# A change to a kernel

A Trainium2 kernel in raw Bass. Each change is traced through the code before it is run; then its result is given, and at the end why.

## The inputs

From the reference program:

~~~python
kernel_name = 'mk_macaron_d1_jaxref_r4_932f1e'
_drawn_inputs = setup_inputs
def setup_inputs(seed: int=0):
    np.random.seed(seed)
    _w = jnp.asarray
    def _L0_attn_setup():
        import jax, jax.numpy as jnp
        from jax import lax
        import numpy as np
        INPUT_DIM, STATE_DIM, CONV_K, EXPAND = (256, 16, 4, 2)
        INNER = INPUT_DIM * EXPAND
        BATCH, SEQ = (2, 512)
        key = jax.random.key(seed)
        ks = jax.random.split(key, 6)
        x = jax.random.normal(ks[0], (BATCH, SEQ, INPUT_DIM), jnp.float32)
        W_in = jax.random.normal(ks[1], (2 * INNER, INPUT_DIM), jnp.float32) * 0.02
        conv_w = jax.random.normal(ks[2], (INNER, 1, CONV_K), jnp.float32) * 0.1
        conv_b = jnp.zeros((INNER,), jnp.float32)
        A_log = jax.random.normal(ks[3], (INNER, STATE_DIM), jnp.float32)
        D = jnp.ones((INNER,), jnp.float32)
        W_out = jax.random.normal(ks[4], (INPUT_DIM, INNER), jnp.float32) * 0.02
        return {'x': x, 'W_in': W_in, 'conv_w': conv_w, 'conv_b': conv_b, 'A_log': A_log, 'D': D, 'W_out': W_out}
    _L0_attn_in = _L0_attn_setup()
    def _L0_ffn_setup():
        import jax, jax.numpy as jnp
        import numpy as np
        SINKHORN_ITERS = 8
        TEMPERATURE = 1.0
        EPS = 1e-06
        def sinkhorn(t):
            t = jnp.log(jnp.clip(t, EPS)) / TEMPERATURE
            for _ in range(SINKHORN_ITERS):
                t = t - jax.nn.logsumexp(t, axis=-2, keepdims=True)
                t = t - jax.nn.logsumexp(t, axis=-1, keepdims=True)
            return jnp.exp(t)
        key = jax.random.key(seed)
        k1, k2, k3 = jax.random.split(key, 3)
        B, N, D, E = (4, 1024, 256, 8)
        x = jax.random.normal(k1, (B, N, D), dtype=jnp.float32)
        gate_w = jax.random.normal(k2, (D, E), dtype=jnp.float32) * D ** (-0.5)
        experts = jax.random.normal(k3, (E, D, D), dtype=jnp.float32) * D ** (-0.5)
        return {'x': x, 'gate_w': gate_w, 'experts': experts}
    _L0_ffn_in = _L0_ffn_setup()
    _d = {'L0_attn_x': _L0_attn_in['x'], 'L0_attn_W_in': _L0_attn_in['W_in'], 'L0_attn_conv_w': _L0_attn_in['conv_w'], 'L0_attn_conv_b': _L0_attn_in['conv_b'], 'L0_attn_A_log': _L0_attn_in['A_log'], 'L0_attn_D': _L0_attn_in['D'], 'L0_attn_W_out': _L0_attn_in['W_out'], 'L0_ffn_gate_w': _L0_ffn_in['gate_w'], 'L0_ffn_experts': _L0_ffn_in['experts']}
    _x0 = _d['L0_attn_x']
    _d['L0_attn_x'] = jax.random.normal(jax.random.fold_in(jax.random.key(seed), 1), (8, 2048, 256), dtype=_x0.dtype)
    del _x0
    return _d
def setup_inputs(seed=0):
    import zlib
    import numpy as np
    out = dict(_drawn_inputs(seed))
    spreads = {'L0_attn_conv_b': (0.0, 0.1), 'L0_attn_D': (1.0, 0.592)}
    factors = {'L0_attn_A_log': 7.58}
    for name, (base, spread) in spreads.items():
        noise = np.random.default_rng([zlib.crc32(name.encode()), seed]).standard_normal(out[name].shape)
        drawn = base * np.exp(spread * noise) if base else spread * noise
        out[name] = jnp.asarray(drawn.astype(out[name].dtype))
    for name, factor in factors.items():
        out[name] = (out[name] * factor).astype(out[name].dtype)
    return out
~~~

## The kernel

This version passes the check below. Parts that the changes do not touch are left out, as marked.

~~~python
from contextlib import ExitStack
import numpy as np
import concourse.bass as bass
from concourse import mybir
ALU = mybir.AluOpType
ACT = mybir.ActivationFunctionType
F32 = mybir.dt.float32
BF16 = mybir.dt.bfloat16
I32 = mybir.dt.int32
U32 = mybir.dt.uint32
AX = mybir.AxisListType
P = 128
NB = 8
NT = 2048
D = 256
KD = D // P
T = NT // P
E = 8
DENSE = NB - 1
M = NT // E
NH = M // P
SL = E * NH
R = NB * E
# ... lines 24 to 27 left out
N = 16
KC = 4
CH = 512
C = NT // CH
# ... lines 32 to 37 left out
def constants(nc, g, w, ctx):
    def sb(name, shape, dt=F32):
        return ctx.enter_context(nc.sbuf_tensor(name, shape, dt))
    g.ident = sb("ident", [P, P])
    g.ones = sb("ones", [P, P])
# ... lines 43 to 56 left out
    g.passed_dve, g.passed_pool, g.passed_sp = (
        ctx.enter_context(nc.semaphore(n)) for n in ("passed_dve", "passed_pool", "passed_sp"))
    g.loaded, g.gate_loaded = (ctx.enter_context(nc.semaphore(n)) for n in ("weights_loaded", "gate_loaded"))
    with ExitStack() as c2:
        zrow = c2.enter_context(nc.sbuf_tensor("zero_row", [E, D], F32))
        zeroed = ctx.enter_context(nc.semaphore("zeroed"))
        a_loaded = ctx.enter_context(nc.semaphore("a_log_loaded"))
        a_exp = ctx.enter_context(nc.semaphore("a_exp_done"))
        zero_stored = ctx.enter_context(nc.semaphore("zero_rows_stored"))
        block = c2.enter_context(nc.Block())
        @block.gpsimd
        def _(pool):
# ... lines 69 to 72 left out
            nc.gpsimd.affine_select(out=g.ident[:], in_=g.ident[:], compare_op=ALU.not_equal, fill=1.0,
                                    base=0, pattern=[[-1, P]], channel_multiplier=1)
# ... lines 75 to 96 left out
def route(nc, g, x, tag, last=None):
    x_in = x.rearrange("b (p t) d -> b p t d", t=T)
    xn_out = g.normed.rearrange("(b p t) d -> b p t d", p=P, t=T)
    with ExitStack() as ctx:
        held = nc.snapshot_sems()
        rows = ctx.enter_context(nc.sbuf_tensor(f"gate_rows_{tag}", [P, NT // 2], F32))
        with ExitStack() as c1:
            gates_stage(nc, g, x_in, xn_out, rows, tag, last, c1)
        with ExitStack() as c1:
            top_stage(nc, g, rows, tag, last, c1)
        nc.clear_and_free_semaphores(nc.allocated_since(held))
        nc.all_engine_barrier()
def gates_stage(nc, g, x_in, xn_out, rows, tag, last, ctx):
    def sb(name, shape, dt=F32):
        return ctx.enter_context(nc.sbuf_tensor(f"{name}_{tag}", shape, dt))
    def sem(name):
        return nc.alloc_semaphore(f"{name}_{tag}")
# ... lines 114 to 118 left out
    H = 2
    HB = NB // H
    Q = 4
    Z = 2 * Q * 2
    GROUPS = NB * G2 // Q
# ... lines 124 to 130 stand in the diff
    scale = sb("row_scale", [P, 2, Q, 2, H, HB])
    eps = sb("eps", [P, 1])
    WIDTH = HB * E
    wide = sb("wide_gate", [P, KD, 2 * WIDTH - E])
    logit_rows = sb("logit_rows", [P, H * CH])
    turned = [sb(f"turned{i}", [P, KD, 2, P]) for i in range(NU)]
    ps_turn = [ctx.enter_context(nc.psum_tensor(f"ps_turn{i}_{tag}", [P, CH], F32)) for i in range(NP)]
    ps_logit = [ctx.enter_context(nc.psum_tensor(f"ps_logit{h}_{tag}", [P, CH], F32)) for h in range(H)]
    first_in = [sem(f"first_in{i}") for i in range(PARTS)]
    row_in = [sem(f"row_in{u}") for u in range(U)]
    row_out = [sem(f"row_out{u}") for u in range(U)]
    probs = sb("probs", [P, 2, Q, 2, H, HB, E])
    r = sb("token_scale", [P, 2, Q, 2, H, HB])
# ... lines 144 to 161 stand in the diff
    normed_act, normed_dve, turns_done, turned_copied, logits_done, rows_copied, logits_turned, scaled = (
        sem(n) for n in ("normed_act", "normed_dve", "turns_done", "turned_copied", "logits_done", "logit_rows_copied",
                         "logits_turned", "logits_scaled"))
    block = ctx.enter_context(nc.Block())
# ... lines 166 to 173 left out
    def of_tokens(tile, h):
        return tile[:].rearrange("p o q k h b -> p (o q k) h b")[:, :, h, :]
    def of_probs(tile, h):
        return tile[:].rearrange("p o q k h b e -> p (o q k) h (b e)")[:, :, h, :]
# ... lines 178 to 186 stand in the diff
            sp.dma_start(rows_[0][:, i * TP:(i + 1) * TP, :], x_in[0][:, i * TP:(i + 1) * TP, :]).then_inc(first_in[i], 16)
        for b in range(1, U):
            sp.dma_start(rows_[b][:], x_in[b]).then_inc(row_in[b], 16)
# ... lines 190 to 224 left out
    def _(dve):
        def scales(b):
            dve.wait_ge(std_done, b + 1)
            if last:
                nc.vector.reciprocal(scale[:, :, :, :, b // HB, b % HB],
                                     std[b % 2][:].rearrange("p (k q o) -> p o q k", k=2, o=2)).then_inc(shift_done, 2)
# ... lines 231 to 237 stand in the diff
        def normalise(b, t):
            if t == T - ON_DVE:
                dve.wait_ge(shift_done, 2 * (b + 1))
                dve.wait_ge(turns_done, (b + 1) * G2)
            nc.vector.tensor_scalar(rows_[b % U][:, t, :], rows_[b % U][:, t, :], rstd[b % 2][:, t:t + 1],
                                    shift[b % 2][:, t:t + 1], ALU.mult, ALU.add).then_inc(normed_dve, 1)
        nc.vector.memset(eps[:], LN_EPS).then_inc(eps_set, 1)
        for h in range(H):
            nc.vector.memset(of_tokens(r, h), 1.0).then_inc(r_done[h], 1)
# ... lines 247 to 250 left out
        for k in range(KD):
            nc.vector.scalar_tensor_tensor(wide[:, k, WIDTH - E:WIDTH], ps_turn[NP - 1][:, 0:E], -1.0 / D, g.gate_w[:, k, :],
                                           ALU.mult, ALU.add).then_inc(wide_set, 1)
        for b in range(NB):
            for t in range(T):
# ... lines 256 to 262 stand in the diff
                if b and t >= T - ON_DVE and not last:
                    normalise(b - 1, t)
                if b == HB + 1 and t == 0:
                    dve.wait_ge(logits_done, GROUPS // H)
                    nc.vector.tensor_copy(logit_rows[:, 0:CH], ps_logit[0][:]).then_inc(rows_copied, 1)
            dve.wait_ge(stats_done, (b + 1) * T)
# ... lines 269 to 276 stand in the diff
            dve.wait_ge(logits_turned, (o + 1) * 2 * H)
            nc.vector.tensor_tensor(probs[:, o].rearrange("p q k h b e -> p (q k h b) e"),
                                    ps_turn[o][:].rearrange("p (n e) -> p n e", e=E),
                                    scale[:, o].rearrange("p q k h b -> p (q k h b)").unsqueeze(2)
                                    .to_broadcast([P, CH // E, E]), ALU.mult).then_inc(scaled, 1)
# ... lines 282 to 314 stand in the diff
        for o in range(2):
            nc.vector.tensor_tensor(gates[:, o].rearrange("p q k h b e -> p (q k h b) e"),
                                    scaled_p[:, o].rearrange("p q k h b e -> p (q k h b) e"),
                                    r[:, o].rearrange("p q k h b -> p (q k h b)").unsqueeze(2)
                                    .to_broadcast([P, CH // E, E]), ALU.mult).then_inc(gates_done, 1)
        for i in range(0, T // 4, 2):
            copy_rows(nc.vector.tensor_copy, dve, i)
        for o in range(2 if last else 0):
            for k in range(2):
                nc.vector.scalar_tensor_tensor(
                    last.dense_gate[:].rearrange("p (k q o) e -> p o k q e", k=2, o=2)[:, o, k],
                    gates[:, o, :, k, DENSE // HB, DENSE % HB, :], 0.5,
                    scale[:, o, :, k, DENSE // HB, DENSE % HB].unsqueeze(2).to_broadcast([P, Q, E]), ALU.mult, ALU.mult)
    @block.scalar
    def _(act):
        def copy(b, i):
            m = b * G2 + i
            act.wait_ge(turns_done, m + 1)
            act.wait_ge(logits_done, count(m // Q - NU // Q + 1))
# ... lines 334 to 341 stand in the diff
                act.wait_ge(turns_done, (b + 1) * G2)
            nc.scalar.activation(rows_[b % U][:, t, :], rows_[b % U][:, t, :], ACT.Identity,
                                 bias=shift[b % 2][:, t:t + 1], scale=rstd[b % 2][:, t:t + 1]).then_inc(normed_act, 1)
        act.wait_ge(eps_set, 1)
        for b in range(NB):
            for i in range(G2):
# ... lines 348 to 350 left out
                if b and i >= Q and not last:
                    for t in range((i - Q) * 2, (i - Q + 1) * 2):
# ... lines 353 to 355 left out
        nc.scalar.copy(logit_rows[:, CH:2 * CH], ps_logit[1][:]).then_inc(rows_copied, 1)
# ... lines 357 to 361 left out
    def _(pe):
# ... lines 363 to 376 left out
        def logits(n):
            b, half = n // 2, n % 2
            pe.wait_ge(turned_copied, (n + 1) * Q)
            if n == 0:
                pe.wait_ge(wide_set, 1 + KD)
            first = WIDTH - E - b % HB * E
            for k in range(KD):
                for q in range(Q):
                    mm = nc.tensor.matmul(ps_logit[b // HB][q * WIDTH:(q + 1) * WIDTH, half * 2 * P:(half + 1) * 2 * P],
                                          wide[:, k, first:first + WIDTH],
                                          turned_at(n * Q + q)[:, k, :, :].rearrange("p t n -> p (t n)"),
                                          start=(b % HB == 0 and k == 0 and half == 0),
                                          stop=(b % HB == HB - 1 and k == KD - 1 and half == 1))
            mm.then_inc(logits_done, 1)
        pe.wait_ge(g.gate_loaded, 16)
        for k in range(KD):
            mm = nc.tensor.matmul(ps_turn[NP - 1][:, 0:E], g.ones[:], g.gate_w[:, k, :], start=(k == 0), stop=(k == KD - 1))
        mm.then_inc(summed, 1)
        for n in range(GROUPS + 1):
            if n < GROUPS:
                for q in range(Q):
                    transpose(n // 2, n % 2 * Q + q)
            if n:
                logits(n - 1)
        pe.wait_ge(rows_copied, 2)
        for o in range(2):
            for k in range(2):
                for h in range(H):
                    at = h * CH + (k * 2 + o) * P
                    nc.tensor.transpose(ps_turn[o][:].rearrange("p (q k h n) -> p q k h n", k=2, h=H, n=WIDTH)[:, :, k, h, :],
                                        logit_rows[:, at:at + P], g.ident[:]).then_inc(logits_turned, 1)
# ... lines 408 to 425 stand in the diff
                    sums_of_experts(0, i + 1)
        pe.wait_ge(gates_done, 2)
        for t in range(T // 2):
            nc.tensor.transpose(ps_rows[t // 2][:, t % 2 * P:(t % 2 + 1) * P],
                                gates[:, t % 2, t // 2].rearrange("p k h b e -> p (k h b e)"), g.ident[:]).then_inc(rows_turned, 1)
def top_stage(nc, g, rows, tag, last, ctx):
    def sb(name, shape, dt=F32):
        return ctx.enter_context(nc.sbuf_tensor(f"{name}_{tag}", shape, dt))
    def sem(name):
        return nc.alloc_semaphore(f"{name}_{tag}")
# ... lines 436 to 442 left out
    ps_half = ctx.enter_context(nc.psum_tensor(f"ps_half_{tag}", [P, 2 * NH * P], F32))
# ... lines 444 to 447 left out
        sem(n) for n in ("half_turned", "half_copied", "mirrored", "merge_step"))
    token_f = sb("token_f", [P, R, NH])
    ps_t = ctx.enter_context(nc.psum_tensor(f"ps_t_{tag}", [P, CH], F32))
    ps_v = ctx.enter_context(nc.psum_tensor(f"ps_v_{tag}", [P, CH], F32))
    maxed, indexed, replaced, idx_conv, moved, tok_copied, gate_copied = (
        sem(n) for n in ("maxed", "indexed", "replaced", "idx_converted", "slots_turned",
                         "tokens_copied", "gates_copied2"))
# ... lines 455 to 468 stand in the diff
        nc.gpsimd.memset(mirror[:], 0.0).then_inc(mirror_made, 1)
        pool.wait_ge(mirror_made, 1)
        nc.gpsimd.affine_select(out=mirror[:], in_=mirror[:], compare_op=ALU.not_equal, fill=1.0,
                                base=1 - P, pattern=[[1, P]], channel_multiplier=1).then_inc(mirror_made, 1)
        if last:
            nc.gpsimd.iota(last.own_key[:], [[1, E], [E * P, NH]], base=E, channel_multiplier=E,
                           allow_small_or_imprecise_dtypes=True)
            nc.gpsimd.tensor_scalar(centre[0][:], g.ident[:], 1.0 / D, None, ALU.subtract).then_inc(centre_made, 1)
            nc.gpsimd.tensor_scalar(centre[1][:], g.ones[:], -1.0 / D, None, ALU.mult).then_inc(centre_made, 1)
    @block.sync
    def _(sp):
# ... lines 480 to 487 stand in the diff
            s = slice(8 * k, 8 * k + 8)
            if k:
                dve.wait_ge(replaced, k)
# ... lines 491 to 514 left out
        def index_shift(ab, eq, gp, one, two, filler):
            after(ab, gp)
            a = step_of(nc.vector.tensor_tensor(one, buf_gap, buf_above, ALU.mult))
# ... lines 518 to 527 left out
        ab = step_of(nc.vector.tensor_tensor(buf_above, yv, xv, ALU.is_gt))
        eq = step_of(nc.vector.tensor_tensor(buf_equal, yv, xv, ALU.is_equal))
        after(moved_i)
        gp = step_of(nc.vector.tensor_tensor(buf_gap, yi, xi, ALU.subtract))
        high = step_of(nc.vector.tensor_tensor(merged_v[0][:], xv, yv, ALU.max))
        shift, _ = index_shift(ab, eq, gp, swap[:], other[:], lambda: 0)
# ... lines 534 to 540 left out
        ab = step_of(nc.vector.tensor_tensor(pairs(above, 0), pairs(merged_v[0], 1), pairs(merged_v[0], 0), ALU.is_gt))
        for n in range(1, M.bit_length()):
# ... lines 543 to 547 left out
            eq = step_of(nc.vector.tensor_tensor(buf_equal, pairs(v, 1), pairs(v, 0), ALU.is_equal))
            after(high_i, low_i)
            gp = step_of(nc.vector.tensor_tensor(buf_gap, pairs(i, 1), pairs(i, 0), ALU.subtract))
            high = step_of(nc.vector.tensor_tensor(pairs(v2, 0), pairs(v, 0), pairs(v, 1), ALU.max))
            shift, low = index_shift(ab, eq, gp, one, two, lambda: step_of(
                nc.vector.tensor_tensor(pairs(v2, 1), pairs(v, 0), pairs(v, 1), ALU.min)))
            if d > 1:
                after(high, low)
                d = d // 2
                ab = step_of(nc.vector.tensor_tensor(pairs(above, 0), pairs(v2, 1), pairs(v2, 0), ALU.is_gt))
# ... lines 558 to 570 left out
    def _(act):
# ... lines 572 to 574 left out
        def copy_dense(t):
            if t >= NS:
                act.wait_ge(dense_out[t % NS], t // NS * 16)
# ... lines 578 to 668 left out
        mm = nc.tensor.matmul(bank[:, at:at + T], k.at_part[i % k.NU][:, q % k.GQ, :], k.at_tile[:, q, :],
                              start=(q % NH == 0), stop=(q % NH == NH - 1))
# ... lines 671 to 689 left out
def mixer(nc, g, x, ctx):
    def sb(name, shape, dt=F32):
        return ctx.enter_context(nc.sbuf_tensor(name, shape, dt))
    def sem(name):
        return nc.alloc_semaphore(name)
    def ps(name):
        return ctx.enter_context(nc.psum_tensor(name, [P, CH], F32))
    TH = T // 2
    NF, NC = 3, 4
    NS, NX, NY, NOUT = 6, 3, 2, 2
# ... lines 700 to 702 left out
    FILL, READ, PICK = FFN, FFN + 7, FFN - 0
    SET = 35
    EARLY = (J * N - READ + 1) // 2 - 1
# ... lines 706 to 739 left out
    stats = sb("m_stats", [P, T, 6])
    moments = sb("m_moments", [P, T, 2])
    rstd = sb("m_rstd", [P, T])
    shift = sb("m_shift", [P, T])
    eps = sb("m_eps", [P, 1])
    ps_states = ctx.enter_context(nc.psum_tensor("ps_states", [P, NT], F32))
    ps_sum = [ps_states[:, c * CH:(c + 1) * CH] for c in range(C)]
# ... lines 747 to 757 left out
        sem(n) for n in ("res_done", "res_copied", "res_gated", "xc_done", "soft_step", "soft_done", "drive_done"))
# ... lines 759 to 762 left out
    pick_turned, pick_copied, expert_done, routed_scaled = (
        sem(n) for n in ("pick_turned", "pick_copied", "expert_done", "routed_scaled"))
# ... lines 765 to 775 left out
    stats_done, moments_done, log_done, rstd_done, shift_done, normed, x1_turned, x1t_copied = (
        sem(n) for n in ("m_stats_done", "m_moments_done", "m_log_var_done", "m_rstd_done", "m_shift_done",
                         "m_normed", "x1_turned", "x1t_copied"))
# ... lines 779 to 877 left out
    def _(sp):
        def load_expert(nb, e):
            sp.wait_ge(expert_done, count(nb * SL + (e - 2) * NH + NH if e >= 2 else nb * SL))
# ... lines 881 to 930 left out
    def _(pool):
# ... lines 932 to 954 left out
        def add_x(nb, i):
            pool.wait_ge(back_in[i], nb * 16 * TH)
            pool.sem_inc(g.passed_pool, 1)
            nc.gpsimd.dma_start(out=x1[:, i * TH:(i + 1) * TH, :],
                                in_=x_v[bass.ds(nb, 1), :, i * TH:(i + 1) * TH, :].rearrange("a p t d -> p (a t) d"),
                                accum_op=ALU.add).then_inc(x_in[i], 16)
        def add_result(b, i):
# ... lines 962 to 966 left out
            nc.gpsimd.dma_start(out=x2_v[bass.ds(b, 1), :, 2 * i:2 * i + 2, :].rearrange("a p t d -> p (a t) d"),
                                in_=rows_out[i % NOUT][:], accum_op=ALU.add).then_inc(x2_added[i % NOUT], 16)
        def add_first_units(i):
# ... lines 970 to 973 left out
            nc.gpsimd.dma_start(out=x2_v[END, :, i * TH:(i + 1) * TH, :], in_=x1[:, i * TH:(i + 1) * TH, :],
                                accum_op=ALU.add).then_inc(end_added[i], 16)
        def add_last_unit(i):
# ... lines 977 to 979 left out
            nc.gpsimd.dma_start(out=x2_v[END, :, 4 * i:4 * i + 4, :],
                                in_=delta[i // 2][:, i % 2 * 4 * D:(i % 2 + 1) * 4 * D].rearrange("p (t d) -> p t d", t=4),
                                accum_op=ALU.add).then_inc(end_out, 16)
        def add_step(b, j):
            pool.wait_ge(soft_done, b * J + j + 1)
            pool.sem_inc(g.passed_pool, 1)
            nc.gpsimd.dma_start(out=delta[j % 2][:], in_=xc_now[j], accum_op=ALU.add).then_inc(step_added[j % 2], 16)
# ... lines 987 to 1039 left out
    def _(dve):
# ... lines 1041 to 1065 left out
        def gate(b, j):
# ... lines 1067 to 1073 left out
            for c in range(C if last else 0):
                dve.wait_ge(end_summed, c + 1)
                s = slice(c * CH, (c + 1) * CH)
                nc.vector.tensor_tensor(gate_of[j][:, s], ps_sum[c][:], gate_of[j][:, s], ALU.mult).then_inc(gated, 1)
# ... lines 1078 to 1089 left out
        def body(b, first, more, last):
            if not last:
                set_rows(b + 1)
            for j in range(J):
                for n in range(N):
# ... lines 1095 to 1098 left out
                    nc.vector.tensor_tensor_scan(state[held(q)][:], state[held(q)][:], drive[j % 2][:], 0.0,
                                                 ALU.mult, ALU.add).then_inc(state_ready, 1)
# ... lines 1101 to 1124 left out
        nc.vector.memset(eps[:], LN_EPS).then_inc(setup, 1)
# ... lines 1126 to 1129 left out
        def join(p):
# ... lines 1131 to 1136 left out
            nc.vector.tensor_tensor(rows, rows, state[BROUGHT + i][:, at:at + 2 * D], ALU.add).then_inc(x1_joined, 2)
        def measure_pair(p):
            dve.wait_ge(x1_joined, 2 * p + 2)
            for t in (2 * p, 2 * p + 1):
                nc.vector.bn_stats(stats[:, t, :], x1[:, t, :]).then_inc(stats_done, 1)
# ... lines 1142 to 1165 left out
        nc.vector.tensor_tensor(delta[0][:], delta[0][:], xc_now[0], ALU.add).then_inc(early_step, 1)
# ... lines 1167 to 1170 left out
    def _(act):
        def read_bank(nb, s):
            act.wait_ge(pick_turned, nb * SL + min(s + 1, SL))
            act.wait_ge(expert_done, nb * SL + s)
# ... lines 1175 to 1179 left out
            if s:
                act.wait_ge(routed_out[(s - 1) % NY], (nb * (SL // NY) + (s - 1) // NY) * 16)
                nc.scalar.activation(routed[(s - 1) % NY][:], ps_rows[0][:, CH - D:CH], ACT.Identity,
                                     scale=gate_now[:, s - 1:s]).then_inc(routed_scaled, 1)
        def deviation(nb, i):
            half = slice(i * TH, (i + 1) * TH)
            act.wait_ge(moments_done, nb * T + (i + 1) * TH)
            act.wait_ge(normed, count((nb - 2) * T + (i + 1) * TH))
            nc.scalar.activation(rstd[:, half], moments[:, half, 1], ACT.Ln, bias=eps[:, 0:1]).then_inc(log_done, 1)
            act.wait_ge(log_done, 2 * nb + i + 1)
            nc.scalar.activation(rstd[:, half], rstd[:, half], ACT.Exp, scale=-0.5).then_inc(rstd_done, 1)
# ... lines 1191 to 1224 left out
        def begin_sum(b, j):
            act.wait_ge(*pair_landed(b, j * (N // 2)))
            for c in range(C):
                act.wait_ge(sum_opened, (b * J + j - 1) * C + c + 1)
                nc.scalar.copy(ps_sum[c][:], state[held(j * N + 1)][:, c * CH:(c + 1) * CH]).then_inc(sum_begun, 1)
# ... lines 1230 to 1239 left out
        def activate(b, j):
# ... lines 1241 to 1250 left out
            nc.scalar.activation(xc_now[j], delta[j % 2][:], ACT.Silu, bias=g.conv_b[:, j:j + 1]).then_inc(xc_done, 1)
        def soft_exp(b, j):
            u = b * J + j
            act.wait_ge(xc_done, u)
            nc.scalar.activation(delta[j % 2][:], xc_now[j], ACT.Exp, scale=-1.0).then_inc(soft_step, 1)
        def soft_log(b, j):
            u = b * J + j
            act.wait_ge(soft_step, u + 1)
            nc.scalar.activation(delta[j % 2][:], delta[j % 2][:], ACT.Ln, bias=1.0).then_inc(soft_done, 1)
# ... lines 1260 to 1320 left out
        for s in range(SL + 1):
            if s < SL:
                act.wait_ge(pick_turned, s + 1)
                act.wait_ge(expert_done, count(s - 1))
                nc.scalar.copy(picked_t[s % 2][:].rearrange("p k n -> p (k n)"), ps_sum[s % 2][:, 0:KD * P]
                               ).then_inc(pick_copied, 1)
            if s:
                act.wait_ge(expert_done, s)
                nc.scalar.activation(early(ROUTED, s - 1), ps_sum[2 + (s - 1) % 2][:, 0:D], ACT.Identity,
                                     scale=g.slot_gate[:, 0, s - 1:s]).then_inc(routed_scaled, 1)
# ... lines 1331 to 1382 left out
    def _(pe):
        def fill_bank(nb, s):
# ... lines 1385 to 1389 left out
            if s:
# ... lines 1391 to 1395 left out
                mm.then_inc(expert_done, 1)
# ... lines 1397 to 1521 left out
        for s in range(SL + 1):
# ... lines 1523 to 1528 left out
            if s:
# ... lines 1530 to 1537 left out
                mm.then_inc(expert_done, 1)
# ... lines 1539 to 1553 left out
        for engine in range(2):
# ... lines 1555 to 1565 left out
def ffn(nc, g, last, x, out, ctx):
    def sb(name, shape, dt=F32):
        return ctx.enter_context(nc.sbuf_tensor(name, shape, dt))
    def sem(name):
        return ctx.enter_context(nc.semaphore(name))
    def ps(name):
        return ctx.enter_context(nc.psum_tensor(name, [P, CH], F32))
    Q = DENSE * SL
# ... lines 1574 to 1582 left out
    stats = sb("f_stats", [P, Q, 6])
    moments = sb("f_moments", [P, Q, 2])
    std = sb("f_std", [P, Q])
    factor = sb("f_factor", [P, Q])
    eps = sb("f_eps", [P, 1])
# ... lines 1588 to 1607 left out
    turned, copied, product, summed, moments_done, std_done, inverse_done, factor_done = (
        sem(n) for n in ("f_turned", "f_copied", "f_product", "f_summed", "f_moments_done", "f_std_done", "f_inverse_done",
                         "f_factor_done"))
    made, part_turned, part_copied, split, looked, look_step, rows_set, stats_done = (
        sem(n) for n in ("f_made", "f_part_turned", "f_part_copied", "f_won_split", "f_looked", "f_look_step", "f_rows_set",
                         "f_stats_done"))
    dense_in = [sem(f"f_dense_in{i}") for i in range(ND)]
    rows_in, weight_step, dense_step, dense_out = (sem(n) for n in ("f_rows_in", "f_weight_step", "f_dense_step", "f_dense_out"))
# ... lines 1616 to 1628 left out
    block = ctx.enter_context(nc.Block())
    def landed(q):
        return picked_in[q % NI], (q // NI + 1) * 16
    def stored(q):
        return row_out[q % NO], (q // NO + 1) * 16
    @block.sync
# ... lines 1635 to 1640 stand in the diff
        for half in range(2):
            tiles = slice(half * T // 2, (half + 1) * T // 2)
            sp.wait_ge(dense_step, (half + 1) * T // 2 * E)
            sp.dma_start(last.out[DENSE, :, tiles, :], finished[:, tiles, :]).then_inc(dense_out, 16)
        sp.wait_ge(dense_out, 2 * 16)
    @block.gpsimd
    def _(pool):
# ... lines 1648 to 1674 left out
        for i in range(NO):
            pool.wait_ge(row_out[i], Q // NO * 16)
    @block.vector
    def _(dve):
        def statistics(i):
            for q in range(i * G4, (i + 1) * G4):
                dve.wait_ge(*landed(q))
                nc.vector.bn_stats(stats[:, q, :], picked[q % NX][:]).then_inc(stats_done, 1)
            dve.wait_ge(stats_done, (i + 1) * G4)
            for q in range(i * G4, (i + 1) * G4):
                nc.vector.bn_aggr(moments[:, q, :], stats[:, q, :]).then_inc(moments_done, 1)
        def factors(i):
            four = slice(i * G4, (i + 1) * G4)
            dve.wait_ge(std_done, i + 1)
            nc.vector.reciprocal(std[:, four], std[:, four]).then_inc(inverse_done, 1)
            dve.wait_ge(inverse_done, i + 1)
            nc.vector.tensor_tensor(factor[:, four], std[:, four], slot_gate[:, four], ALU.mult).then_inc(factor_done, 1)
# ... lines 1692 to 1698 left out
        def select(b):
# ... lines 1700 to 1705 left out
            nc.vector.tensor_reduce(found[:].rearrange("p s c -> p (s c)"), chosen[:].rearrange("p s c t -> p (s c) t"),
                                    AX.X, ALU.add).then_inc(look_step, 1)
# ... lines 1708 to 1711 left out
            nc.vector.tensor_tensor(lost[:], won_key[:], last.own_key[:], ALU.not_equal).then_inc(look_step, 1)
# ... lines 1713 to 1715 left out
        def weights():
# ... lines 1717 to 1719 left out
            nc.vector.tensor_tensor(weight[:], lane[0][:].unsqueeze(2).to_broadcast([P, T, E]),
                                    g.expert_of[:, 0:E].unsqueeze(1).to_broadcast([P, T, E]), ALU.is_equal).then_inc(weight_step, 1)
            dve.wait_ge(weight_step, 3)
            nc.vector.tensor_tensor(weight[:], weight[:], last.dense_gate[:], ALU.mult).then_inc(weight_step, 1)
            dve.wait_ge(weight_step, 4)
            nc.vector.scalar_tensor_tensor(weight[:], lane[1][:].unsqueeze(2).to_broadcast([P, T, E]), 0.0, weight[:],
                                           ALU.is_gt, ALU.mult).then_inc(weight_step, 1)
        def join(t):
# ... lines 1728 to 1731 left out
            for e in range(E):
                dve.wait_ge(dense_step, t * E + e)
                nc.vector.scalar_tensor_tensor(finished[:, t, :], dense[t % ND][:, e, :], weight[:, t, e:e + 1],
                                               finished[:, t, :], ALU.mult, ALU.add).then_inc(dense_step, 1)
        def finish(q):
            dve.wait_ge(product, q // 2 + 1)
            dve.wait_ge(factor_done, q // G4 + 1)
            nc.vector.scalar_tensor_tensor(picked[q % NX][:], ps_out[q // 2 % NB2][:, q % 2 * D:(q % 2 + 1) * D], factor[:, q:q + 1], picked[q % NX][:],
                                           ALU.mult, ALU.add).then_inc(summed, 1)
        nc.vector.tensor_copy(ident_b[:], g.ident[:]).then_inc(made, 1)
        nc.vector.memset(eps[:], LN_EPS).then_inc(made, 1)
# ... lines 1743 to 1767 left out
    def _(act):
        def deviation(i):
            act.wait_ge(moments_done, (i + 1) * G4)
            nc.scalar.activation(std[:, i * G4:(i + 1) * G4], moments[:, i * G4:(i + 1) * G4, 1], ACT.Sqrt,
                                 bias=eps[:, 0:1]).then_inc(std_done, 1)
# ... lines 1773 to 1786 left out
    def _(pe):
        def spread(i):
# ... lines 1789 to 1807 left out
        def look_up(b):
            pe.wait_ge(split, 4)
            pe.wait_ge(part_copied, Q // HALF)
# ... lines 1811 to 1825 left out
        def apply_expert(j):
            pe.wait_ge(copied, j + 1)
            pe.wait_ge(summed, count(2 * (j - NB2 + 1)))
            for s in range(2):
                for k in range(KD):
                    mm = nc.tensor.matmul(ps_out[j % NB2][:, s * D:(s + 1) * D], picked_t[j % NB2][:, s, k, :],
                                          last.expert[:, j % (SL // 2), k, :], start=(k == 0), stop=(k == KD - 1))
            mm.then_inc(product, 1)
        for i in range(table.GROUPS):
            spread(i)
# ... lines 1836 to 1842 left out
def program(nc, w, g):
    with ExitStack() as ctx:
# ... lines 1845 to 1848 left out
        with ExitStack() as c1:
            mixer(nc, g, w.x, c1)
        nc.clear_and_free_semaphores(nc.allocated_since(held))
        nc.all_engine_barrier()
        with ExitStack() as c1:
            last = Bag()
            last.expert = c1.enter_context(nc.sbuf_tensor("last_expert", [P, E, KD, D], F32))
# ... lines 1856 to 1861 stand in the diff
            ffn(nc, g, last, g.x2, w.out, c1)
def kernel(L0_attn_x, L0_attn_W_in, L0_attn_conv_w, L0_attn_conv_b, L0_attn_A_log, L0_attn_D, L0_attn_W_out,
           L0_ffn_gate_w, L0_ffn_experts):
# ... lines 1865 to 1882 left out
    w.out = nc.dram_tensor("out", (NB, NT, D), F32, kind="ExternalOutput").ap()
    g.normed = nc.dram_tensor("normed_rows", (NB * NT, D), F32).ap()
    g.routed = nc.dram_tensor("routed_rows", (YR, D), F32).ap()
    g.dense = nc.dram_tensor("dense_rows", (T, P, E * D), F32).ap()
    g.x2 = nc.dram_tensor("x2_rows", (NB, NT, D), F32).ap()
# ... lines 1888 to 1890 left out
~~~

## The check

Each version is built for the chip and then run in the instruction-level simulator with its race detector on. The run must end, and the outputs must be finite and agree with the reference within bounds. A version can fail by a data race, a semaphore race, a deadlock, NaN or inf, wrong values, a read of memory that it has not written, or a refusal by the build. The simulator fills memory that was never written with NaN and refuses most reads of bytes that still belong to an earlier tile. The race detector takes semaphore waits and drains, with what follows from them, as order. Queue order serves between TensorE's matmuls and transposes, except in the row-tile case below; on another engine it does not order a compute instruction's write after an earlier compute instruction's read, whatever the distance. It also counts as data races, when nothing orders them, two engines on one PSUM bank and 32-partition quadrant, reads included; two matmuls from different row tiles of one tiling mode into one bank and quadrant; and two Pool instructions in which different Q7 cores both read or both write the same 16 partitions, the cores being counted from each operand's start partition. A wait on an engine's compute instruction covers its earlier compute instructions. Most reads of SBUF or PSUM bytes last written under another tensor's name are refused, padding included.

## Change 1, to the kernel above

~~~diff
--- before.py
+++ after.py
@@ -124,7 +124,7 @@
     ON_DVE = 8
     rows_ = [sb(f"rows{u}", [P, T, D]) for u in range(U)]
     stats = [sb(f"stats{u}", [P, T, 6]) for u in range(2)]
-    moments = [sb(f"moments{u}", [P, T, 2]) for u in range(2)]
+    means, apart, spread = ([sb(f"{n}{u}", [P, T]) for u in range(2)] for n in ("means", "apart", "spread"))
     std = [sb(f"std{u}", [P, T]) for u in range(2)]
     rstd = [sb(f"rstd{u}", [P, T]) for u in range(2)]
     shift = [sb(f"shift{u}", [P, T]) for u in range(2)]
@@ -144,18 +144,19 @@
     token_sum = sb("token_sum", [P, 2, Q, 2, H, HB])
     scaled_p = sb("scaled_probs", [P, 2, Q, 2, H, HB, E])
     gates = sb("gates", [P, 2, Q, 2, H, HB, E])
-    own = sb("own_batch", [HB, HB, E])
-    expert_scale = [sb(f"expert_scale{h}", [HB, HB, E]) for h in range(H)]
-    inverse = [sb(f"inverse{h}", [HB, HB * E]) for h in range(H)]
-    inverse_done = [sem(f"inverse_done{h}") for h in range(H)]
-    ps_sum = [ps_logit[h][0:HB, 0:HB * E] for h in range(H)]
+    STRIP = P // Q
+    own = sb("own_batch", [P, HB, E])
+    own_sum = [sb(f"own_sum{h}", [P, HB * E]) for h in range(H)]
+    expert_scale = [sb(f"expert_scale{h}", [P, HB * E]) for h in range(H)]
+    ps_sum = [ps_logit[h][:, 0:HB * E] for h in range(H)]
+    sums_cleared = sem("sums_cleared")
     ps_scale = [ps_turn[4 + h][:, 0:HB * E] for h in range(H)]
     ps_rows = ps_turn[0:4]
     own_made, probs_ready, sums_ready, gates_done, rows_turned = (
         sem(n) for n in ("own_made", "probs_ready", "sums_ready", "gates_done", "rows_turned"))
-    r_done, sums_done, expert_done, scale_spread, token_scaled = (
-        [sem(f"{n}{h}") for h in range(H)] for n in ("token_scale_done", "expert_sums_done", "expert_scale_done",
-                                                     "scale_spread", "token_scaled"))
+    r_done, sums_done, own_done, sum_spread, expert_done, token_scaled = (
+        [sem(f"{n}{h}") for h in range(H)] for n in ("token_scale_done", "expert_sums_done", "own_sum_done",
+                                                     "sum_spread", "expert_scale_done", "token_scaled"))
     eps_set, summed, wide_set, stats_done, moments_done, std_done, rstd_done, shift_done = (
         sem(n) for n in ("eps_set", "gate_summed", "wide_gate_set", "stats_done", "moments_done", "std_done", "rstd_done",
                          "shift_done"))
@@ -178,9 +179,10 @@
     @block.gpsimd
     def _(pool):
         nc.gpsimd.memset(own[:], 0.0).then_inc(own_made, 1)
-        pool.wait_ge(own_made, 1)
-        nc.gpsimd.affine_select(out=own[:], in_=own[:], compare_op=ALU.not_equal, fill=1.0,
-                                base=0, pattern=[[1, HB], [0, E]], channel_multiplier=-1).then_inc(own_made, 1)
+        for strip in range(Q):
+            pool.wait_ge(own_made, strip + 1)
+            nc.gpsimd.affine_select(out=own[:], in_=own[:], compare_op=ALU.not_equal, fill=1.0, base=strip * STRIP,
+                                    pattern=[[1, HB], [0, E]], channel_multiplier=-1).then_inc(own_made, 1)
     @block.sync
     def _(sp):
         for i in range(PARTS):
@@ -231,7 +233,7 @@
                 return
             nc.vector.reciprocal(rstd[b % 2][:], std[b % 2][:]).then_inc(rstd_done, 1)
             dve.wait_ge(rstd_done, b + 1)
-            nc.vector.scalar_tensor_tensor(shift[b % 2][:], moments[b % 2][:, :, 0], -1.0, rstd[b % 2][:],
+            nc.vector.scalar_tensor_tensor(shift[b % 2][:], means[b % 2][:], -0.5, rstd[b % 2][:],
                                            ALU.mult, ALU.mult).then_inc(shift_done, 1)
             nc.vector.tensor_copy(scale[:, :, :, :, b // HB, b % HB],
                                   rstd[b % 2][:].rearrange("p (k q o) -> p o q k", k=2, o=2)).then_inc(shift_done, 1)
@@ -256,7 +258,7 @@
                 if t == 0 or (b == 0 and t % TP == 0):
                     dve.wait_ge(*landed(b, t))
                 if t == 0 and b >= 2:
-                    dve.wait_ge(moments_done, (b - 1) * T)
+                    dve.wait_ge(moments_done, (b - 1) * 5)
                 nc.vector.bn_stats(stats[b % 2][:, t, :], rows_[b % U][:, t, :]).then_inc(stats_done, 1)
                 if b and t == TP:
                     scales(b - 1)
@@ -269,8 +271,15 @@
             if b >= 2:
                 dve.wait_ge(*((std_done, b - 1) if last else (normed_act, act_normed(b - 1))))
             dve.sem_inc(g.passed_dve, 1)
-            for t in range(T):
-                nc.vector.bn_aggr(moments[b % 2][:, t, :], stats[b % 2][:, t, :]).then_inc(moments_done, 1)
+            even, odd = ([stats[b % 2][:, :, 3 * i + j] for j in range(3)] for i in range(2))
+            nc.vector.tensor_tensor(apart[b % 2][:], even[1], odd[1], ALU.subtract).then_inc(moments_done, 1)
+            nc.vector.tensor_tensor(spread[b % 2][:], even[2], odd[2], ALU.add).then_inc(moments_done, 1)
+            nc.vector.tensor_tensor(means[b % 2][:], even[1], odd[1], ALU.add).then_inc(moments_done, 1)
+            dve.wait_ge(moments_done, b * 5 + 1)
+            nc.vector.scalar_tensor_tensor(apart[b % 2][:], apart[b % 2][:], D / 4.0, apart[b % 2][:], ALU.mult, ALU.mult
+                                           ).then_inc(moments_done, 1)
+            dve.wait_ge(moments_done, b * 5 + 4)
+            nc.vector.tensor_tensor(spread[b % 2][:], spread[b % 2][:], apart[b % 2][:], ALU.add).then_inc(moments_done, 1)
         scales(NB - 1)
         dve.wait_ge(shift_done, 2 * NB)
         for o in range(2):
@@ -282,33 +291,35 @@
         dve.wait_ge(scaled, 2)
         flat = probs[:].rearrange("p o q k h b e -> p (o q k h b e)")
         nc.vector.tensor_scalar(flat, flat, CLIP, None, ALU.max).then_inc(probs_ready, 1)
+        dve.wait_ge(rows_copied, 2)
+        for h in range(H):
+            nc.vector.memset(ps_sum[h], 0.0).then_inc(sums_cleared, 1)
+        def keep_own(h, i):
+            dve.wait_ge(sums_done[h], i + 1)
+            nc.vector.tensor_tensor(own_sum[h][:], ps_sum[h], own[:].rearrange("p b e -> p (b e)"), ALU.mult
+                                    ).then_inc(own_done[h], 1)
         def scale_of_experts(h, i):
-            dve.wait_ge(sums_done[h], i + 1)
-            nc.vector.reciprocal(inverse[h][:], ps_sum[h]).then_inc(inverse_done[h], 1)
-            dve.wait_ge(inverse_done[h], i + 1)
-            nc.vector.tensor_tensor(expert_scale[h][:].rearrange("q b e -> q (b e)"), inverse[h][:],
-                                    own[:].rearrange("q b e -> q (b e)"), ALU.mult).then_inc(expert_done[h], 1)
-        def sums_of_tokens(h, i):
-            dve.wait_ge(scale_spread[h], i + 1)
+            dve.wait_ge(sum_spread[h], i + 1)
+            nc.vector.reciprocal(expert_scale[h][:], ps_scale[h]).then_inc(expert_done[h], 1)
+            dve.wait_ge(expert_done[h], i + 1)
             nc.vector.tensor_tensor(of_probs(scaled_p, h), of_probs(probs, h),
-                                    ps_scale[h].unsqueeze(1).to_broadcast([P, Z, HB * E]), ALU.mult
+                                    expert_scale[h][:].unsqueeze(1).to_broadcast([P, Z, HB * E]), ALU.mult
                                     ).then_inc(token_scaled[h], 1)
+        def scale_of_tokens(h, i):
             dve.wait_ge(token_scaled[h], i + 1)
             nc.vector.tensor_reduce(of_tokens(token_sum, h), of_probs(scaled_p, h).rearrange("p z (b e) -> p z b e", e=E),
                                     AX.X, ALU.add).then_inc(sums_ready, 1)
-        def scale_of_tokens(h, i):
             dve.wait_ge(sums_ready, H * i + h + 1)
             nc.vector.reciprocal(of_tokens(r, h), of_tokens(token_sum, h)).then_inc(r_done[h], 1)
-        dve.wait_ge(probs_ready, 1)
-        dve.wait_ge(own_made, 2)
-        scale_of_experts(0, 0)
+        dve.wait_ge(own_made, Q + 1)
+        keep_own(0, 0)
         for i in range(ITERS):
             for h in range(H):
-                sums_of_tokens(h, i)
+                scale_of_experts(h, i)
                 if h + 1 < H:
-                    scale_of_experts(h + 1, i)
+                    keep_own(h + 1, i)
                 elif i + 1 < ITERS:
-                    scale_of_experts(0, i + 1)
+                    keep_own(0, i + 1)
                 scale_of_tokens(h, i)
         for h in range(H):
             dve.wait_ge(r_done[h], ITERS + 1)
@@ -334,8 +345,8 @@
             nc.scalar.copy(turned_at(m)[:].rearrange("p k t n -> p (k t n)"),
                            ps_turn[m % NP][:]).then_inc(turned_copied, 1)
         def deviation(b):
-            act.wait_ge(moments_done, (b + 1) * T)
-            nc.scalar.activation(std[b % 2][:], moments[b % 2][:, :, 1], ACT.Sqrt, bias=eps[:, 0:1]).then_inc(std_done, 1)
+            act.wait_ge(moments_done, (b + 1) * 5)
+            nc.scalar.activation(std[b % 2][:], spread[b % 2][:], ACT.Sqrt, bias=eps[:, 0:1], scale=1.0 / D).then_inc(std_done, 1)
         def normalise(b, t):
             if t == 0:
                 act.wait_ge(shift_done, 2 * (b + 1))
@@ -408,18 +419,19 @@
         def sums_of_experts(h, i):
             pe.wait_ge(r_done[h], i + 1)
             for z in range(Z):
-                mm = nc.tensor.matmul(ps_sum[h], of_tokens(r, h)[:, z, :], of_probs(probs, h)[:, z, :],
-                                      start=(z == 0), stop=(z == Z - 1))
+                strip = z % Q * STRIP
+                mm = nc.tensor.matmul(ps_sum[h][strip:strip + HB, :], of_tokens(r, h)[:, z, :], of_probs(probs, h)[:, z, :],
+                                      start=(z < Q), stop=(z >= Z - Q))
             mm.then_inc(sums_done[h], 1)
-        def spread_scale(h, i):
-            pe.wait_ge(expert_done[h], i + 1)
-            nc.tensor.matmul(ps_scale[h], g.ones[0:HB, :], expert_scale[h][:].rearrange("q b e -> q (b e)"),
-                             start=True, stop=True).then_inc(scale_spread[h], 1)
+        def spread_sums(h, i):
+            pe.wait_ge(own_done[h], i + 1)
+            nc.tensor.matmul(ps_scale[h], g.ones[:], own_sum[h][:], start=True, stop=True).then_inc(sum_spread[h], 1)
         pe.wait_ge(probs_ready, 1)
+        pe.wait_ge(sums_cleared, H)
         sums_of_experts(0, 0)
         for i in range(ITERS):
             for h in range(H):
-                spread_scale(h, i)
+                spread_sums(h, i)
                 if h + 1 < H:
                     sums_of_experts(h + 1, i)
                 elif i + 1 < ITERS:
@@ -455,14 +467,14 @@
     merged = sem("merged")
     ps_mirror = ctx.enter_context(nc.psum_tensor(f"ps_mirror_{tag}", [P, 2 * M], F32))
     FINAL = (M.bit_length() - 1) % 2
-    NS, EARLY = 3, 11
+    NS, EARLY = 3, 14
     if last:
         centre = [sb(f"centre{i}", [P, P]) for i in range(2)]
         ps_centre = [ctx.enter_context(nc.psum_tensor(f"ps_centre{i}_{tag}", [P, CH], F32)) for i in range(2)]
         centre_made, centre_done, centre_copied = (sem(n) for n in ("centre_made", "centre_done", "centre_copied"))
         dense = [sb(f"dense{i}", [P, E, D]) for i in range(NS)]
         dense_done, dense_copied = sem("dense_done"), sem("dense_copied")
-        dense_out = [sem(f"dense_out{i}") for i in range(NS)]
+        dense_out = last.dense_out
     block = ctx.enter_context(nc.Block())
     @block.gpsimd
     def _(pool):
@@ -480,8 +492,6 @@
         for t in range(T if last else 0):
             sp.wait_ge(dense_copied, (t + 1) * E // 2)
             sp.dma_start(g.dense[t], dense[t % NS][:].rearrange("p e f -> p (e f)")).then_inc(dense_out[t % NS], 16)
-        for i in range(NS if last else 0):
-            sp.wait_ge(dense_out[i], len(range(i, T, NS)) * 16)
     @block.vector
     def _(dve):
         for k in range(M // 8):
@@ -1635,6 +1645,7 @@
     def _(sp):
         sp.dma_start(finished[:], x.rearrange("b (p t) d -> b p t d", t=T)[DENSE]).then_inc(rows_in, 16)
         for t in range(T):
+            sp.wait_ge(last.dense_out[t % 3], (t // 3 + 1) * 16)
             if t >= ND:
                 sp.wait_ge(dense_step, (t - ND + 1) * E)
             sp.dma_start(dense[t % ND][:].rearrange("p e f -> p (e f)"), g.dense[t]).then_inc(dense_in[t % ND], 16)
@@ -1856,6 +1867,7 @@
             last.own_key = c1.enter_context(nc.sbuf_tensor("own_key", [P, SL], F32))
             last.dense_t = [c1.enter_context(nc.sbuf_tensor(f"dense_t{i}", [P, KD, 2, P], F32)) for i in range(T // 2)]
             last.dense_gate = c1.enter_context(nc.sbuf_tensor("dense_gate", [P, T, E], F32))
+            last.dense_out = [c1.enter_context(nc.semaphore(f"dense_stored{i}")) for i in range(3)]
             last.expert_in, last.filled = (c1.enter_context(nc.semaphore(n)) for n in ("last_expert_in", "out_filled"))
             last.out = w.out.rearrange("b (p t) d -> b p t d", t=T)
             route(nc, g, g.x2, "mid", last)
~~~

### Trace

1. The diff, hunk by hunk.
   - `moments` becomes `means, apart, spread`, each [P,16] and double buffered.
   - `own` grows to [P,HB,E]. `own_sum` replaces `inverse`, and `expert_scale` is [P,32]. `ps_sum` spans all 128 partitions. New semaphores are `sums_cleared`, `own_done` and `sum_spread`.
   - Pool builds `own` in four strips.
   - The shift reads `means` with -0.5.
   - The `moments_done` counts go from T to 5 per batch, and `bn_aggr` becomes five DVE instructions.
   - The DVE Sinkhorn loop is reordered.
   - `deviation` takes `spread` with scale 1/D.
   - The PE sums go to four column strips, and a ones matmul spreads them.
   - `EARLY` goes from 11 to 14, and `dense_out` comes from `last`.
   - SP's closing waits on `dense_out` in `top_stage` are removed.
   - `ffn` SP waits on `last.dense_out` before each load.
   - `program` allocates those three semaphores.

2. Statistics arithmetic. `even` is columns 0..2 and `odd` is columns 3..5 of `stats`. If these hold count, mean and count times variance, the joint sum of squares is the two sums plus (difference)² · 128·128/256. That factor is 64 = `D / 4.0`. With `scale=1.0 / D` it is the variance. `means` holds the sum of the two means, so -0.5 gives minus the mean. The Trainium skill does not say the layout of `bn_stats`, so a small doubt stays.

3. Statistics ordering.
   - For b=0 the increments are 1 apart, 2 spread, 3 means, 4 apart squared, 5 spread total. Waits at `b * 5 + 1` and `b * 5 + 4` cover the operands. For b=7 they are 36 and 39, and `deviation(7)` waits 40.
   - Is rewriting for b=2 ordered after the reads of b=0? The wait `(b - 1) * 5` = 5 closes the DVE reads of `stats`, `apart` and `spread`.
   - ACT's read of `spread` is closed by `std_done` ≥ b-1 when `last` is set, otherwise by the `normed_act` wait. That same normalisation waited `shift_done`, which covers the read of `means`.

4. `own`. The affine value is 32·strip + b - p, zero at p = 32·strip + b. Five increments arrive (memset plus four), each strip waits for the one before, and DVE waits `Q + 1` = 5.

5. PSUM strips.
   - HB=4, Z=16, STRIP=32. z=0..3 carry `start` on partitions 0, 32, 64 and 96; z=12..15 carry `stop`.
   - Does one strip's start clear another's bits? The Trainium skill's PSUM page states that `first_mm` clears a bank by the quadrants written, so four strips are four independent groups.
   - Rows 4..31 of each strip hold zero from the memset, which follows `rows_copied` ≥ 2, hence both copies out of the `ps_logit` banks. PE waits `sums_cleared` ≥ 2. All matmuls use K=128, so no second row tile appears.
   - `own_sum` keeps each batch's own row, and a ones matmul over 128 partitions adds the four strips and broadcasts the sum. The reciprocal then gives the scale that the earlier version used.

6. Sinkhorn loop.
   - i=0: `keep_own(0,0)` gives `own_done[0]`=1; PE spreads, then sums h=1. DVE takes `sum_spread[0]`≥1, reciprocal and product, `keep_own(1,0)`, then `r_done[0]`=2. PE spreads h=1, then sums (0,1) on `r_done[0]`≥2. DVE's `keep_own(0,1)` waits `sums_done[0]`≥2, already enabled. The cycle closes without a wait on the future. A middle trip repeats this, and on the last trip both engines skip the next sum.
   - `own_sum` is rewritten only after `sum_spread`. `expert_scale` is rewritten after a `token_scaled` wait, and `scaled_p` after `sums_ready`. `token_sum` is safe through `r_done`, PE and `sums_done`.
   - The removed DVE wait on `probs_ready` is covered, since `sums_done` follows PE's own `probs_ready` wait.
   - Bank `ps_scale[h]` is written again only after `own_done`, which follows the reciprocal that read it. No fault here.

7. Dense rows in DRAM. Store t increments `dense_out[t % 3]` by 16. `ffn` load t waits (t//3+1)·16: t=0 needs 16 on slot 0, t=7 needs 48 on slot 1, t=15 needs 96 on slot 0. Those are exact totals, and `copy_dense` allows no overlapping stores in one slot. The semaphores are allocated before `route` takes `held`, so its clear leaves them alone. The DRAM read is ordered.

8. What else did the removed waits guard? `sp.wait_ge(dense_out[i], len(range(i, T, NS)) * 16)` also held the end of `top_stage` until every store had finished reading `dense[t % NS]`, which is SBUF owned by that stage.
   - The remaining waits are `act.wait_ge(dense_out[t % NS], t // NS * 16)`. For t=15 that is slot 0 ≥ 80, store 12; t=14 covers store 11 and t=13 covers store 10.
   - Stores 13, 14 and 15, in slots 1, 2 and 0, are therefore unfinished as far as any wait shows. All three 8 KiB-per-partition tiles may still be read.

9. Does the stage exit or `nc.all_engine_barrier()` supply that order? A barrier brings engine queues together. The Trainium skill's DMA page says that the ordering an author has is the DMA's completion semaphore. Nothing printed at the exit waits on `dense_out`, and `clear_and_free_semaphores` touches others. EARLY=14 makes more tiles early but adds no wait for the last three.

10. Are those bytes reused? `dense{i}` comes from `sb` in the context of `top_stage`, closed when `route` returns. `ffn` then allocates from the level where `rows` (4 KiB) began.
    - `ffn`'s `finished` alone needs 16 rows of 256 fp32 = 16 KiB, and there are also ND dense tiles of 8 KiB, the picked rows, statistics and tables. The old tiles cover 24 KiB behind `rows` and the top-stage buffers.
    - Exact addresses rest on left-out allocations, but an `ffn` layout of tens of KiB reaching none of those 24 KiB is improbable.

11. Are the new writers ordered? SP starts `finished` before any `dense_out` wait. DVE writes `ident_b`, `eps` and later tiles, and Pool gathers `picked`, none with a wait on `dense_out` in the printed lines. SP's load t=0 waits only for store 0, while its destination may overlay slots held by stores 13 to 15. The full counts for stores 13, 14 and 15 are reached only at t=13, 14 and 15, long after other tiles are written. So a store's SBUF read and an `ffn` write stand unordered.

12. Weighing. The statistics and Sinkhorn rewrites close. The riskiest change is the stage's early exit with three stores still reading freed SBUF. The forecast is a data race between those DMA reads and the first `ffn` writes on the reused bytes, with the overlap itself the only inferred part.

Verdict before the run: it fails with a data race (chance of passing: 13 in 100).

### Result

The version failed with a data race.

~~~text
RaceCondition: Single-core race (core 0)
WRITE(f_picked23) without proper synchronization with prior op READ(dense0_mid) that updates dense_stored0 to 96, but this WRITE only waited on dense_stored0 >= 80 since its last clear or decrement (528 increments before that are not counted). Both are SDMA packets (numbered per (queue, engine) ring, over the whole run, in the order their producers registered them): prior is packets on HWDGE queue of SP (qSPDynamicHW) engines 0,1,2,3,4,5,6,7,8,9,10,11,12,13,14,15 (#278 on engine 0); current is packets on SWDGE queue 0 (qPoolDynamic) engines 0,1,2,3,4,5,6,7,8,9,10,11,12,13,14,15 (#641 on engine [cut]
Prior Instruction I-11727 :  SP DMACopy wait:S[dense_copied_mid]>=64 out=[dt.float32@dense_rows_set+3932160:[[2048, 128], [1, 2048]]] in=[dt.float32@dense0_mid_set:[[2048, 128], [1, 2048]]] queue=qSPDynamicHW mode=Copy oob_is_err=True cce_op=AluOpType.bypass single_packet=False ant_dge_precooked=True  update:S[dense_stored0]+=16
Current Instruction I-12727 :  PL DMACopy out=[dt.float32@f_picked23_set:[[256, 128], [1, 256]]] in=[dt.float32@x2_rows_set:[[256, 16384], [1, 256]], dt.uint32@slot_token_set+23:[[128, 128], [1, 1]], R[Pool_last_index_12725]] queue=qPoolDynamic mode=Copy oob_is_err=True cce_op=AluOpType.bypass single_packet=False ant_dge_precooked=False  update:S[f_picked_in23]+=16
~~~

## Trying a fix

Steps 8 and 11 found it. The prior `READ(dense0_mid)` at offset 3932160 = 15·262144 is store 15, which brings `dense_stored0` to 96; Pool's gather into `f_picked23` carries only the 80 from `copy_dense`. SP must hold every store's full count before `top_stage` ends.

~~~diff
--- before.py
+++ after.py
@@ -493,4 +493,6 @@
             sp.wait_ge(dense_copied, (t + 1) * E // 2)
             sp.dma_start(g.dense[t], dense[t % NS][:].rearrange("p e f -> p (e f)")).then_inc(dense_out[t % NS], 16)
+        for i in range(NS if last else 0):
+            sp.wait_ge(dense_out[i], len(range(i, T, NS)) * 16)
     @block.vector
     def _(dve):
~~~

SP waits for 96, 80 and 80, the exact totals of six, five and five stores, before the barrier that precedes `ffn`. That orders all writers of the freed bytes, not Pool alone, and needs no extra SBUF. The waits in `ffn` then hold already, and the semaphores still outlive `route`. What may still show is a fault that the race hid: wrong values from the `bn_stats` layout, or a later semaphore race. Chance of passing: 88 in 100.

The patched version passed the check.

The run confirms that the restored loop removes the reported race and that no second fault in the check lay behind it; the patched version was not run on a chip. The patch cures the fault. It gives up the overlap of the last stores with what follows `top_stage`, and leaves the new SP waits in `ffn` redundant. "SP must hold" is too strong: waits ahead of every writer that reuses the bytes would also do. The offset 3932160 is that of the store's write in `dense_rows`, not of its read.

## Why change 1 failed

A DMA store may still be reading its SBUF source until its full completion count has arrived; in this kernel no wait ahead of the gather showed that it was done, and without a wait nothing orders DMAs across engines. Before the change SP's closing loop gave that order; the new waits in `ffn` hold only SP's loads, each for the store of the rows that it loads. A run on a chip could go wrong too: a gather that overtook the store would corrupt `g.dense`; how often was not measured.

The trace in hindsight. Steps 7 to 11 decided it, with Pool's gathers named among the unordered writers. Step 11 listed SP's own loads as well, which is too broad: within one ring a later packet's write comes after an earlier packet's read, so such a load is unordered only where its packets for the same bytes run on another engine than the store's. Step 10's overlap rested on left-out allocations and was marked as inferred; the message settles it. Step 9 rested on the printed exit lines; the message confirms that nothing supplied the order. The doubt in step 2 about the `bn_stats` layout is settled for the simulator, since the patched version keeps that arithmetic and passes. The trace named no second fault, and the run showed none.

To carry over. When a change moves a DMA store's completion wait to the later reader of its DRAM destination, check separately what orders the store's read of its SBUF source before the first write of another tensor to that memory.
